# Feed-forward product regrouped over pairs of row tiles with seven half-size block products, precombined weights and resized pools

A Trainium2 kernel in Tile, reviewed for correctness before it was run.

## The reference

~~~python
import numpy as np
import jax
import jax.numpy as jnp
def _softmax(x, axis=-1):
    return jax.nn.softmax(x, axis=axis)
def _gelu(x):
    return jax.nn.gelu(x, approximate=True)
def _silu(x):
    return jax.nn.silu(x)
def _sigmoid(x):
    return jax.nn.sigmoid(x)
def _layernorm(x, axis=-1, eps=1e-05):
    m = jnp.mean(x, axis=axis, keepdims=True)
    v = jnp.var(x, axis=axis, keepdims=True)
    return (x - m) / jnp.sqrt(v + eps)
def _scatter_add(tgt, idx, src, axis=0):
    return tgt.at[idx].add(src)
def _segment_sum(src, seg, n):
    return jax.ops.segment_sum(src, seg, n)
kernel_name = 'mk_xattn_ffn_d1_seqx_r2_b63e39'
def setup_inputs(seed: int=0):
    np.random.seed(seed)
    _w = jnp.asarray
    def _rec_inputs():
        import jax
        import jax.numpy as jnp
        _rk = jax.random.key(seed)
        x = -0.000125 + 0.9999 * jax.random.normal(jax.random.fold_in(_rk, 1), (8, 1024, 1024), jnp.float32)
        _lenS = 1024 - jax.random.randint(jax.random.fold_in(_rk, 7), (8,), 0, max(1, 1024 // 4) + 1, jnp.int32)
        _lenS2 = 64 - jax.random.randint(jax.random.fold_in(_rk, 8), (8,), 0, max(1, 64 // 4) + 1, jnp.int32)
        _ctx_2048P = jax.random.normal(jax.random.fold_in(_rk, 11), (8, 16, 1024), jnp.float32)
        _ctx_2048c = jax.random.dirichlet(jax.random.fold_in(_rk, 511), 0.3 * jnp.ones((16,), jnp.float32), (8, 64))
        _ctx_2048t = jnp.einsum('bsk,bkd->bsd', _ctx_2048c, _ctx_2048P)
        _ctx_2048t = _ctx_2048t * jax.lax.rsqrt(jnp.mean(jnp.square(_ctx_2048t)) + 1e-12) * 0.953939
        ctx_2048 = -0.000514642 + 1.00011 * (_ctx_2048t + 0.3 * jax.random.normal(jax.random.fold_in(_rk, 611), (8, 64, 1024), jnp.float32))
        _validS = jnp.arange(1024)[None, :] < _lenS[:, None]
        _validS2 = jnp.arange(64)[None, :] < _lenS2[:, None]
        _causal = jnp.tril(jnp.ones((1024, 1024), dtype=bool))
        mask_BxS2_bk0 = jnp.logical_not(jnp.broadcast_to(_validS2[:, :], (8, 64)))
        return (x, ctx_2048, mask_BxS2_bk0)
    x, ctx_2048, mask_BxS2_bk0 = _rec_inputs()
    def _L0_xattn_setup():
        import jax, jax.numpy as jnp
        import numpy as np
        key = jax.random.key(seed)
        k1, k2, k3 = jax.random.split(key, 3)
        B, S, D, M = (8, 1024, 1024, 128)
        hidden_states = jax.random.normal(k1, (B, S, D), dtype=jnp.float32)
        memory_tokens = jax.random.normal(k2, (B, M, D), dtype=jnp.float32)
        memory_mask = jax.random.randint(k3, (B, M), 0, 2).astype(jnp.bool_)
        return {'hidden_states': hidden_states, 'memory_tokens': memory_tokens, 'memory_mask': memory_mask}
    _L0_xattn_all = _L0_xattn_setup()
    _L0_xattn_in = {k: v for k, v in _L0_xattn_all.items() if k in ()}
    del _L0_xattn_all
    def _L0_ffn_setup():
        import math
        import jax, jax.numpy as jnp
        import numpy as np
        DIM = 1024
        RANK = 8
        B, T = (4, 2048)
        def _orthogonal(key, n):
            a = jax.random.normal(key, (n, n), dtype=jnp.float32)
            q, r = jnp.linalg.qr(a)
            q = q * jnp.sign(jnp.diagonal(r))[None, :]
            return q
        key = jax.random.key(seed)
        kx, kf = jax.random.split(key)
        x = jax.random.normal(kx, (B, T, DIM), dtype=jnp.float32)
        fkeys = jax.random.split(kf, RANK)
        factors = jnp.stack([_orthogonal(fkeys[r], DIM) * (r + 1) ** (-0.5) for r in range(RANK)])
        bias = jnp.zeros((DIM,), dtype=jnp.float32)
        return {'x': x, 'factors': factors, 'bias': bias}
    _L0_ffn_all = _L0_ffn_setup()
    _L0_ffn_in = {k: v for k, v in _L0_ffn_all.items() if k in ('factors', 'bias')}
    del _L0_ffn_all
    return {'x': x, 'ctx_2048': ctx_2048, 'mask_BxS2_bk0': mask_BxS2_bk0, 'L0_ffn_factors': _L0_ffn_in['factors'], 'L0_ffn_bias': _L0_ffn_in['bias']}
def reference(x, ctx_2048, mask_BxS2_bk0, L0_ffn_factors, L0_ffn_bias):
    import jax
    import jax.numpy as jnp
    def _L0_xattn_ref(hidden_states, memory_tokens, memory_mask):
        import jax, jax.numpy as jnp
        import numpy as np
        B, S, D = hidden_states.shape
        scale = 1.0 / jnp.sqrt(jnp.asarray(D, hidden_states.dtype))
        scores = jnp.einsum('bsd,bmd->bsm', hidden_states, memory_tokens) * scale
        neg_inf = jnp.asarray(-1e+30, scores.dtype)
        scores = jnp.where(memory_mask[:, None, :], scores, neg_inf)
        attn = jax.nn.softmax(scores, axis=-1)
        readout = jnp.einsum('bsm,bmd->bsd', attn, memory_tokens)
        valid_b = jnp.any(memory_mask, axis=-1)
        out = jnp.where(valid_b[:, None, None], readout, jnp.zeros_like(readout))
        return out
    def _L0_ffn_ref(x, factors, bias):
        import math
        import jax, jax.numpy as jnp
        import numpy as np
        DIM = 1024
        RANK = 8
        B, T = (4, 2048)
        def _orthogonal(key, n):
            a = jax.random.normal(key, (n, n), dtype=jnp.float32)
            q, r = jnp.linalg.qr(a)
            q = q * jnp.sign(jnp.diagonal(r))[None, :]
            return q
        rank = factors.shape[0]
        mixed = jnp.einsum('btd,rde->bte', x, factors)
        mixed = mixed / math.sqrt(rank) + bias
        return mixed
    x = x + _L0_xattn_ref(_layernorm(x, axis=-1), ctx_2048, mask_BxS2_bk0)
    x = x + _L0_ffn_ref(_layernorm(x, axis=-1), L0_ffn_factors, L0_ffn_bias)
    return x
_drawn_inputs = setup_inputs
def setup_inputs(seed=0):
    import zlib
    import numpy as np
    out = dict(_drawn_inputs(seed))
    spreads = {'L0_ffn_bias': (0.0, 0.1)}
    factors = {}
    for name, (base, spread) in spreads.items():
        noise = np.random.default_rng([zlib.crc32(name.encode()), seed]).standard_normal(out[name].shape)
        drawn = base * np.exp(spread * noise) if base else spread * noise
        out[name] = jnp.asarray(drawn.astype(out[name].dtype))
    for name, factor in factors.items():
        out[name] = (out[name] * factor).astype(out[name].dtype)
    return out
~~~

## The kernel before

This version passed the check below.

~~~python
import math
from contextlib import ExitStack
import concourse.bass as bass
import concourse.tile as tile
from concourse import mybir
from concourse.bass import ts
from concourse.masks import make_identity
from concourse._compat import with_exitstack
F32 = mybir.dt.float32
AF = mybir.ActivationFunctionType
ALU = mybir.AluOpType
AX = mybir.AxisListType
EPS = 1e-5
NEG = 1e30
AHEAD = 14
@with_exitstack
def kernel_body(
    ctx: ExitStack,
    tc: tile.TileContext,
    x: bass.AP,
    mem: bass.AP,
    mask: bass.AP,
    factors: bass.AP,
    bias: bass.AP,
    out: bass.AP,
):
    nc = tc.nc
    P = 128
    B, S, D = x.shape
    M = mem.shape[1]
    R = factors.shape[0]
    NK = D // P
    NH = D // 512
    NT = B * S // P
    TPB = S // P
    RH = R // 2
    SCALE = 1.0 / math.sqrt(D)
    ISR = 1.0 / math.sqrt(R)
    xf = x.flatten_outer_dims()
    of = out.flatten_outer_dims()
    const = ctx.enter_context(tc.tile_pool(name="const", bufs=1))
    xpool = ctx.enter_context(tc.tile_pool(name="xpool", bufs=AHEAD + 6))
    fpool = ctx.enter_context(tc.tile_pool(name="fpool", bufs=3))
    work = ctx.enter_context(tc.tile_pool(name="work", bufs=2))
    small = ctx.enter_context(tc.tile_pool(name="small", bufs=4))
    ps_t = ctx.enter_context(tc.tile_pool(name="ps_t", bufs=2, space=bass.MemoryType.PSUM))
    ps_s = ctx.enter_context(tc.tile_pool(name="ps_s", bufs=2, space=bass.MemoryType.PSUM))
    ps_m = ctx.enter_context(tc.tile_pool(name="ps_m", bufs=4, space=bass.MemoryType.PSUM))
    ident = const.tile([P, P], F32, name="ident")
    make_identity(nc, ident)
    neghalf = const.tile([P, 1], F32, name="neghalf")
    nc.gpsimd.memset(neghalf, -0.5)
    mask_raw = const.tile([P, B, M], mask.dtype, name="mask_raw")
    nc.scalar.dma_start(
        mask_raw.rearrange("p b m -> p (b m)"),
        mask.rearrange("b m -> (b m)").partition_broadcast(P),
    )
    maskf = const.tile([P, B, M], F32, name="maskf")
    nc.vector.tensor_copy(maskf, mask_raw)
    valid = const.tile([P, B], F32, name="valid")
    nc.vector.tensor_reduce(valid, maskf, AX.X, ALU.max)
    nc.vector.tensor_scalar(maskf, maskf, NEG, -NEG, ALU.mult, ALU.add)
    bias_bc = const.tile([P, D], F32, name="bias_bc")
    nc.scalar.dma_start(bias_bc, bias.partition_broadcast(P))
    w = const.tile([P, NK, D], F32, name="w")
    fview = factors.rearrange("r (k p) e -> k p r e", p=P)
    def add_factors(step: int):
        k, half = divmod(step, 2)
        f = fpool.tile([P, RH, D], F32, tag="f", name=f"f_{step}")
        nc.sync.dma_start(f, fview[k, :, half * RH : (half + 1) * RH, :])
        if half == 0:
            nc.vector.tensor_add(w[:, k, :], f[:, 0, :], f[:, 1, :])
            for r in range(2, RH):
                nc.vector.tensor_add(w[:, k, :], w[:, k, :], f[:, r, :])
        else:
            for r in range(1, RH):
                nc.gpsimd.tensor_add(f[:, 0, :], f[:, 0, :], f[:, r, :])
            nc.vector.tensor_add(w[:, k, :], w[:, k, :], f[:, 0, :])
    def load_memory(b: int):
        m = work.tile([M, D], F32, tag="mem", name=f"mem_{b}")
        nc.scalar.dma_start(m, mem[b])
        pt = ps_t.tile([P, NK, M], F32, tag="tp", name=f"pmem_{b}")
        for k in range(NK):
            nc.tensor.transpose(pt[:, k, :], m[:, ts(k, P)], ident[:M, :M])
        mT = work.tile([P, NK, M], F32, tag="memT", name=f"memT_{b}")
        nc.scalar.copy(mT, pt)
        return m, mT
    def normed_transposed(src, name: str):
        stats = small.tile([P, NH, 6], F32, tag="stats", name=f"st_{name}")
        for n in range(NH):
            nc.vector.bn_stats(stats[:, n, :], src[:, ts(n, 512)])
        mv = small.tile([P, 2], F32, tag="mv", name=f"mv_{name}")
        nc.vector.bn_aggr(mv, stats)
        rstd = small.tile([P, 1], F32, tag="rstd", name=f"rs_{name}")
        nc.gpsimd.tensor_scalar_add(rstd, mv[:, 1:2], EPS)
        nc.gpsimd.tensor_tensor(rstd, rstd, neghalf, ALU.pow)
        h = work.tile([P, D], F32, tag="h", name=f"h_{name}")
        nc.vector.tensor_scalar(h, src, mv[:, 0:1], rstd, ALU.subtract, ALU.mult)
        hT = work.tile([P, NK, P], F32, tag="hT", name=f"hT_{name}", bufs=3)
        for g in range(NK // 4):
            pt = ps_t.tile([P, 4, P], F32, tag="tp", name=f"pt_{name}_{g}")
            for j in range(4):
                nc.tensor.transpose(pt[:, j, :], h[:, ts(4 * g + j, P)], ident)
            nc.scalar.copy(hT[:, 4 * g : 4 * g + 4, :], pt)
        return hT
    def attention(i: int, m, mT):
        b = i // TPB
        xt = xpool.tile([P, D], F32, tag="x", name=f"x_{i}")
        nc.sync.dma_start(xt, xf[ts(i, P), :])
        hT = normed_transposed(xt, f"a{i}")
        sc = ps_s.tile([P, M], F32, tag="s", name=f"sc_{i}")
        for k in range(NK):
            nc.tensor.matmul(sc, hT[:, k, :], mT[:, k, :], start=(k == 0), stop=(k == NK - 1))
        s = small.tile([P, M], F32, tag="sm", name=f"sm_{i}")
        nc.vector.scalar_tensor_tensor(s, sc, SCALE, maskf[:, b, :], ALU.mult, ALU.add)
        nmax = small.tile([P, 1], F32, tag="nmax", name=f"nmax_{i}")
        nc.vector.tensor_reduce(nmax, s, AX.X, ALU.max, negate=True)
        e = small.tile([P, M], F32, tag="e", name=f"e_{i}")
        den = small.tile([P, 1], F32, tag="den", name=f"den_{i}")
        nc.scalar.activation(e, s, AF.Exp, bias=nmax, accum_out=den)
        rden = small.tile([P, 1], F32, tag="rden", name=f"rden_{i}")
        nc.vector.reciprocal(rden, den)
        nc.vector.tensor_mul(rden, rden, valid[:, b : b + 1])
        pe = ps_s.tile([M, P], F32, tag="s", name=f"pe_{i}")
        nc.tensor.transpose(pe, e, ident)
        eT = small.tile([M, P], F32, tag="eT", name=f"eT_{i}")
        nc.scalar.copy(eT, pe)
        for n in range(NH):
            ro = ps_m.tile([P, 512], F32, tag="mm", name=f"ro_{i}_{n}")
            nc.tensor.matmul(ro, eT, m[:, ts(n, 512)], start=True, stop=True)
            nc.vector.scalar_tensor_tensor(
                xt[:, ts(n, 512)], ro, rden, xt[:, ts(n, 512)], ALU.mult, ALU.add
            )
        return xt
    def feed_forward(i: int, xt):
        hT = normed_transposed(xt, f"f{i}")
        nc.gpsimd.tensor_add(xt, xt, bias_bc)
        acc = [ps_m.tile([P, 512], F32, tag="mm", name=f"y_{i}_{n}") for n in range(NH)]
        for k in range(NK):
            for n in range(NH):
                nc.tensor.matmul(
                    acc[n], hT[:, k, :], w[:, k, ts(n, 512)], start=(k == 0), stop=(k == NK - 1)
                )
        for n in range(NH):
            nc.vector.scalar_tensor_tensor(
                xt[:, ts(n, 512)], acc[n], ISR, xt[:, ts(n, 512)], ALU.mult, ALU.add
            )
        nc.gpsimd.dma_start(of[ts(i, P), :], xt)
    NSTEP = 2 * NK
    done = 0
    held = {}
    m = mT = None
    for i in range(NT + AHEAD):
        if i < NT:
            if i % TPB == 0:
                m, mT = load_memory(i // TPB)
            held[i] = attention(i, m, mT)
        upto = NSTEP if i + 1 >= AHEAD else min(NSTEP, i + 1)
        while done < upto:
            add_factors(done)
            done += 1
        if i >= AHEAD:
            feed_forward(i - AHEAD, held.pop(i - AHEAD))
_INS = ["x", "ctx_2048", "mask_BxS2_bk0", "L0_ffn_factors", "L0_ffn_bias"]
_OUTS = [((8, 1024, 1024), "float32")]
def kernel(**inputs):
    import numpy as _np
    import concourse.bacc as _bacc
    import concourse.tile as _tile
    from concourse import mybir as _mybir
    from concourse.bass_utils import run_bass_kernel_spmd as _run
    nc = _bacc.Bacc("TRN2", target_bir_lowering=False, num_devices=1)
    arrays, args = {}, []
    for name in _INS:
        a = _np.ascontiguousarray(inputs[name])
        arrays[f"in_{name}_dram"] = a
        args.append(nc.dram_tensor(f"in_{name}_dram", a.shape, _mybir.dt.from_np(a.dtype), kind="ExternalInput").ap())
    for i, (shape, dtype) in enumerate(_OUTS):
        dt = _mybir.dt.from_np(_np.dtype(dtype))
        args.append(nc.dram_tensor(f"out_{i}_dram", shape, dt, kind="ExternalOutput").ap())
    with _tile.TileContext(nc) as tc:
        kernel_body(tc, *args)
    r = _run(nc, [arrays], core_ids=[0])
    got = tuple(r.results[0][f"out_{i}_dram"] for i in range(len(_OUTS)))
    return got[0]
~~~

## The change

The feed-forward matmul now handles two 128-row tiles together as a 2x2 block product in the Winograd form of Strassen's scheme. It issues seven block products where a direct product of the pair needs eight, which cuts TensorE work. The weight combinations are built once after the factor sum (`t1`, `t3`, `t4`, with T2 written over the B12 quarter of `w`), and the activation combinations are built per pair. PSUM banks `u` and `v` carry shared partial sums that are read out between products. The look-ahead and the x and factor pools shrink to make room for the new buffers.

~~~diff
--- before.py
+++ after.py
@@ -11,9 +11,9 @@
 ALU = mybir.AluOpType
 AX = mybir.AxisListType
 EPS = 1e-5
 NEG = 1e30
-AHEAD = 14
+AHEAD = 12
 @with_exitstack
 def kernel_body(
     ctx: ExitStack,
     tc: tile.TileContext,
@@ -38,10 +38,10 @@
     ISR = 1.0 / math.sqrt(R)
     xf = x.flatten_outer_dims()
     of = out.flatten_outer_dims()
     const = ctx.enter_context(tc.tile_pool(name="const", bufs=1))
-    xpool = ctx.enter_context(tc.tile_pool(name="xpool", bufs=AHEAD + 6))
-    fpool = ctx.enter_context(tc.tile_pool(name="fpool", bufs=3))
+    xpool = ctx.enter_context(tc.tile_pool(name="xpool", bufs=AHEAD + 4))
+    fpool = ctx.enter_context(tc.tile_pool(name="fpool", bufs=2))
     work = ctx.enter_context(tc.tile_pool(name="work", bufs=2))
     small = ctx.enter_context(tc.tile_pool(name="small", bufs=4))
     ps_t = ctx.enter_context(tc.tile_pool(name="ps_t", bufs=2, space=bass.MemoryType.PSUM))
     ps_s = ctx.enter_context(tc.tile_pool(name="ps_s", bufs=2, space=bass.MemoryType.PSUM))
@@ -95,9 +95,9 @@
         nc.gpsimd.tensor_scalar_add(rstd, mv[:, 1:2], EPS)
         nc.gpsimd.tensor_tensor(rstd, rstd, neghalf, ALU.pow)
         h = work.tile([P, D], F32, tag="h", name=f"h_{name}")
         nc.vector.tensor_scalar(h, src, mv[:, 0:1], rstd, ALU.subtract, ALU.mult)
-        hT = work.tile([P, NK, P], F32, tag="hT", name=f"hT_{name}", bufs=3)
+        hT = work.tile([P, NK, P], F32, tag="hT", name=f"hT_{name}", bufs=4)
         for g in range(NK // 4):
             pt = ps_t.tile([P, 4, P], F32, tag="tp", name=f"pt_{name}_{g}")
             for j in range(4):
                 nc.tensor.transpose(pt[:, j, :], h[:, ts(4 * g + j, P)], ident)
@@ -131,22 +131,66 @@
             nc.vector.scalar_tensor_tensor(
                 xt[:, ts(n, 512)], ro, rden, xt[:, ts(n, 512)], ALU.mult, ALU.add
             )
         return xt
-    def feed_forward(i: int, xt):
-        hT = normed_transposed(xt, f"f{i}")
-        nc.gpsimd.tensor_add(xt, xt, bias_bc)
-        acc = [ps_m.tile([P, 512], F32, tag="mm", name=f"y_{i}_{n}") for n in range(NH)]
-        for k in range(NK):
-            for n in range(NH):
+    KH = NK // 2
+    bq = [[w[:, kh * KH : (kh + 1) * KH, ts(nh, 512)] for nh in range(2)] for kh in range(2)]
+    t1 = const.tile([P, KH, 512], F32, name="t1")
+    t3 = const.tile([P, KH, 512], F32, name="t3")
+    t4 = const.tile([P, KH, 512], F32, name="t4")
+    def combine_factors():
+        nc.vector.tensor_sub(t1, bq[0][1], bq[0][0])
+        nc.vector.tensor_sub(t3, bq[1][1], bq[0][1])
+        nc.vector.tensor_sub(bq[0][1], bq[1][1], t1)
+        nc.vector.tensor_sub(t4, bq[1][0], bq[0][1])
+    def feed_forward(i: int, xa, xb):
+        ha = normed_transposed(xa, f"f{i}")
+        hb = normed_transposed(xb, f"f{i + 1}")
+        nc.gpsimd.tensor_add(xa, xa, bias_bc)
+        nc.gpsimd.tensor_add(xb, xb, bias_bc)
+        a11, a12 = ha[:, :KH, :], ha[:, KH:, :]
+        a21, a22 = hb[:, :KH, :], hb[:, KH:, :]
+        s1 = work.tile([P, KH, P], F32, tag="s1", name=f"s1_{i}")
+        nc.vector.tensor_add(s1, a21, a22)
+        s2 = work.tile([P, KH, P], F32, tag="s2", name=f"s2_{i}")
+        nc.vector.tensor_sub(s2, s1, a11)
+        s4 = work.tile([P, KH, P], F32, tag="s4", name=f"s4_{i}")
+        nc.vector.tensor_sub(s4, a12, s2)
+        nc.vector.tensor_sub(a21, a11, a21)
+        s3 = a21
+        banks = {}
+        def product(bank: str, lhs, rhs, first: bool):
+            if first:
+                banks[bank] = ps_m.tile([P, 512], F32, tag="mm", name=f"y{bank}_{i}")
+            for k in range(KH):
                 nc.tensor.matmul(
-                    acc[n], hT[:, k, :], w[:, k, ts(n, 512)], start=(k == 0), stop=(k == NK - 1)
+                    banks[bank],
+                    lhs[:, k, :],
+                    rhs[:, k, :],
+                    start=(first and k == 0),
+                    stop=(k == KH - 1),
+                    skip_group_check=True,
                 )
-        for n in range(NH):
+        def give(bank: str, xt, n: int):
             nc.vector.scalar_tensor_tensor(
-                xt[:, ts(n, 512)], acc[n], ISR, xt[:, ts(n, 512)], ALU.mult, ALU.add
+                xt[:, ts(n, 512)], banks[bank], ISR, xt[:, ts(n, 512)], ALU.mult, ALU.add
             )
-        nc.gpsimd.dma_start(of[ts(i, P), :], xt)
+        product("u", a11, bq[0][0], True)
+        give("u", xa, 0)
+        product("v", s1, t1, True)
+        give("v", xb, 1)
+        product("u", s2, bq[0][1], False)
+        give("u", xa, 1)
+        product("v", s4, bq[1][1], False)
+        give("v", xa, 1)
+        product("u", s3, t3, False)
+        give("u", xb, 1)
+        product("z", a12, bq[1][0], True)
+        give("z", xa, 0)
+        product("u", a22, t4, False)
+        give("u", xb, 0)
+        nc.gpsimd.dma_start(of[ts(i, P), :], xa)
+        nc.gpsimd.dma_start(of[ts(i + 1, P), :], xb)
     NSTEP = 2 * NK
     done = 0
     held = {}
     m = mT = None
@@ -158,10 +202,13 @@
         upto = NSTEP if i + 1 >= AHEAD else min(NSTEP, i + 1)
         while done < upto:
             add_factors(done)
             done += 1
-        if i >= AHEAD:
-            feed_forward(i - AHEAD, held.pop(i - AHEAD))
+            if done == NSTEP:
+                combine_factors()
+        j = i - AHEAD
+        if j >= 0 and j % 2 == 1:
+            feed_forward(j - 1, held.pop(j - 1), held.pop(j))
 _INS = ["x", "ctx_2048", "mask_BxS2_bk0", "L0_ffn_factors", "L0_ffn_bias"]
 _OUTS = [((8, 1024, 1024), "float32")]
 def kernel(**inputs):
     import numpy as _np
~~~

## The check

The check is the build for the chip, then a run in the instruction-level simulator with its race detector on. The run must end, and the outputs must be finite and agree with the reference within bounds. The ways it can end:

A. it passes
B. a data race: two accesses to the same memory (SBUF, PSUM or DRAM) that nothing orders, a PSUM bank conflict among them
C. a semaphore race: a wait that different increments can meet, or an increment or clear that is not ordered with a wait and can change what the wait sees
D. deadlock or hang: instructions wait on each other for ever, whether the build finds the cycle, the simulator stops, or the run times out
E. NaN or inf turns up in an output or on the way
F. wrong values: finite, but they differ from the reference by more than the check allows
G. a read of memory that was never written or still holds another tile's data, or an access out of bounds
H. the build refuses the kernel: no space, an operand or instruction that the hardware rules do not allow, or a check of the builder such as low-precision accumulation
I. the chip stops the program with an error

## The review, before the run

**Space in SBUF (least trusted).** All pools are entered through `ctx.enter_context` and stay open together, so their sizes add. Bytes per partition, rounding each tile to 32:
- `const`: before, ident 512, neghalf 32, mask_raw 512, maskf 2048, valid 32, bias_bc 4096 and w 32768 gave 40000. `t1`, `t3` and `t4` are `[P, KH, 512]` F32, 8192 each. New total 64576.
- `xpool`: `bufs=AHEAD + 4` is 16 slots of 4096, or 65536.
- `fpool`: 2 slots of 16384, or 32768.
- `work`: mem 8192, memT 4096, h 8192, hT with `bufs=4` 16384, and s1, s2, s4 at 2 x 2048 each for 12288. Total 49152. `mem` has only 64 partitions but still reserves its bytes on all 128.
- `small`: four slots each of stats 64, sm 256, e 256, eT 512 and five 32-byte tags, or 4992.

The sum is 217024 bytes, about 211.9 KiB. The Trainium skill's SBUF page gives 224 KiB active less 16 KiB of DMA-descriptor scratch, so about 208 KiB (212992 bytes) is usable. The new version is about 4032 bytes over. Dropping the 32-byte rounding saves only some 600 bytes.

The old version came to 208832 and fitted. The cuts free 32768 (four x slots and one f slot). The additions cost 40960 (24576 + 12288 + 4096 for the fourth hT slot), and only 4160 were spare. With `bufs=3` on hT the total would be 212928, just inside.

**PSUM space.** `ps_t` 2, `ps_s` 2 and `ps_m` 4 make eight banks. `u`, `v` and `z` use three of the four "mm" slots, and earlier `ro` tiles are released by their vector reads. Safe.

**Accumulation.** `start=(first and k == 0)` clears bits once per bank. `u` and `v` lie in different banks, so neither clears the other. Later products add where the bits are set, and `skip_group_check=True` covers resuming after a stop. Each `give` reads the bank between products; Tile orders the next matmul behind that read. Safe.

**Algebra.**
- T1 = B12-B11, T3 = B22-B12 and T2 = B22-T1 (written over B12 after both readers). `t4` = B21-T2, the negated standard T4.
- C11 = P1 + P2, from `u` then `z`.
- C12 = (P1+P6) + (P5+P3).
- C22 = P5 + (P1+P6+P7).
- C21 = P1+P6+P7 + A22·t4, which is correct with the negated sign.

`s3` overwrites `a21` only after `s1` has read it, and no later product needs a21. Float32 cancellation at these magnitudes is mild. Safe.

**Weight order.** At i = 11, `upto` becomes 16, so every factor is added and `combine_factors()` runs once at `done == NSTEP`. The first `feed_forward` is at i = 13. Safe.

**Pairing.** NT = 64 and j runs to 63, so every tile is popped once, and both tiles of a pair are stored. At most 14 x tiles are held in 16 slots. Safe.

**Slots and deadlock.** ha and hb need two of four hT slots. h and tp are consumed within `normed_transposed`. s1, s2 and s4 rotate over two slots with program-order releases. With two f slots each later load waits for the adds of an earlier step. No cycle found.

**Races and semaphores.** There are no hand-written semaphores. The in-place updates of `w`, `a21`, `xa` and `xb` are ordinary tracked accesses. The bias add on GpSimd follows the layernorm reads of the same tile. Safe.

**Uninitialised reads and NaN.** Every combination is fully written before use. The mask and softmax path is unchanged. Safe.

The open question is only whether the allocator's limit is really near 208 KiB; by the count, the build runs out of SBUF before any simulation.

A 0.14, B 0.01, C 0.01, D 0.03, E 0.01, F 0.02, G 0.01, H 0.76, I 0.01
Forecast: H.

## The result

The version was refused by the build.

~~~text
ValueError: Not enough space for pool "small" with 4.875 kb per partition, max_allocated=0 in MemoryType.SB. There was 0.78125 kb per partition left
  Pool allocated at kernel.py:45
  line 229, in kernel: kernel_body(tc, *args)
~~~

## The repair

A later version passed the same check. Against the failing version:

~~~diff
--- before.py
+++ after.py
@@ -12,7 +12,7 @@
 AX = mybir.AxisListType
 EPS = 1e-5
 NEG = 1e30
-AHEAD = 12
+AHEAD = 10
 @with_exitstack
 def kernel_body(
     ctx: ExitStack,
@@ -39,7 +39,7 @@
     xf = x.flatten_outer_dims()
     of = out.flatten_outer_dims()
     const = ctx.enter_context(tc.tile_pool(name="const", bufs=1))
-    xpool = ctx.enter_context(tc.tile_pool(name="xpool", bufs=AHEAD + 4))
+    xpool = ctx.enter_context(tc.tile_pool(name="xpool", bufs=AHEAD + 5))
     fpool = ctx.enter_context(tc.tile_pool(name="fpool", bufs=2))
     work = ctx.enter_context(tc.tile_pool(name="work", bufs=2))
     small = ctx.enter_context(tc.tile_pool(name="small", bufs=4))
@@ -153,7 +153,7 @@
         nc.vector.tensor_add(s1, a21, a22)
         s2 = work.tile([P, KH, P], F32, tag="s2", name=f"s2_{i}")
         nc.vector.tensor_sub(s2, s1, a11)
-        s4 = work.tile([P, KH, P], F32, tag="s4", name=f"s4_{i}")
+        s4 = work.tile([P, KH, P], F32, tag="s4", name=f"s4_{i}", bufs=1)
         nc.vector.tensor_sub(s4, a12, s2)
         nc.vector.tensor_sub(a21, a11, a21)
         s3 = a21
~~~

## Which parts matter

Each of these was run through the same check:

- only the part of the repair at lines 15 to 15 (from `AHEAD = 12`) of the failing version: passed the check
- only the part of the repair at lines 42 to 42 (from `xpool = ctx.enter_context(tc.tile_pool(name="xpool", bufs=AHEAD + 4))`) of the failing version: was refused by the build ("ValueError: Not enough space for pool "work" with 48 kb per partition, max_allocated=0 in MemoryType.SB. There was 44.78125 kb per partition left /   Pool allocated at kernel.py:44 /   line 229, in kernel: kernel_body(tc, *args)")
- only the part of the repair at lines 156 to 156 (from `s4 = work.tile([P, KH, P], F32, tag="s4", name=f"s4_{i}")`) of the failing version: was refused by the build, as before

## Why

The build ran out of SBUF. `small` needs 4.875 kb per partition and 0.78125 kb was left. That is 4992 bytes against 800, a shortfall of 4192.

All SBUF pools are opened with `ctx.enter_context` and stay open together, so their sizes add. Per partition, in bytes, with tiles rounded up to 32:

- `const`: 40000 before. The new `t1`, `t3` and `t4` are each `[P, KH, 512]` in F32, 8192 each, so 64576.
- `xpool`: 16 slots of 4096, 65536.
- `fpool`: 2 slots of 16384, 32768.
- `work`: mem 8192, memT 4096, h 8192, hT 16384 at `bufs=4`, and s1, s2, s4 at 4096 each, 49152.
- `small`: 1248 per slot times 4, 4992.

Two of these match tool text exactly: 4992 is 4.875 kb, and 49152 is the 48 kb for `work` in the second refusal. The first four pools sum to 212032. With the 800 left, that puts the allocator's end at 212832 by this count.

The second refusal gives the same figure. With 17 x slots, `const`, `xpool` and `fpool` come to 166976. Adding the 44.78125 kb left (45856) gives 212832 again.

The version before needed 208832 and fitted with 4000 to spare. The change freed 32768: four x slots and one factor slot. It added 40960: three weight combinations 24576, three activation combinations 12288, and one more hT slot 4096. The net growth of 8192 exceeds the 4000 spare by 4192, the shortfall in the message.

The part runs decide which lines matter.

- `AHEAD = 10` alone passed. `bufs=AHEAD + 4` then gives 14 x slots and frees 8192, which covers 4192 with 4000 left. This is a real cure, since the pools fit. Fourteen slots also serve the schedule: by the code at most `AHEAD + 2`, or 12, x tiles are held at once. All weights are still combined at i = 9, before the first `feed_forward` at i = 11.
- `bufs=AHEAD + 5` alone makes 17 slots and adds 4096. The shortage grows, so the refusal moves forward to `work`. This line does not help; it spends part of what the lower look-ahead freed.
- `bufs=1` on s4 alone frees 2048, which leaves 2144 missing, and the build refused as before.

In the full repair, 15 x slots free 4096 and s4 frees 2048, together 6144, leaving 1952. By this arithmetic `AHEAD = 10` with `AHEAD + 5` but without the s4 line would be 96 bytes short (not run). So the s4 line pays for the extra x slot and is not needed otherwise.

The algebra, accumulation flags and pairing had no part in the fault: the `AHEAD = 10` run leaves them untouched and passes.

Not settled: 212832 is 160 bytes below 208 KiB. Either the allocator's end is that much lower or something outside this count takes 160 bytes. The shortfall of 4192 does not depend on which.

## On a chip

Nothing reached a chip, because the build stopped. The Trainium skill's page on SBUF gives 224 KiB active per partition with 16 KiB of it reserved for DMA-descriptor rings, so about 217024 bytes would fit the physical memory only by using part of that reserve. Harm to the descriptors of the `nc.gpsimd.dma_start` stores is an inference from that page, not run.

## The review in hindsight

The step that decided it was the full sum over pools that are open together, including three 8192-byte constants and tags that inherit `bufs=2`. It gave 217024 against about 212992 and led to H. The sizes it gave for `work` and `small` agree with the tool's figures to the byte.

One flaw is real: "With `bufs=3` on hT the total would be 212928, just inside." This took 208 KiB as the exact limit, although the page says "≈208 KiB". The message shows 4192 missing, and one hT slot frees 4096, so that edit would still be 96 bytes short (not run). The same assumption made the overrun 4032 instead of 4192 and the old spare 4160 instead of 4000. A margin of 64 bytes against an approximate limit should not have been called inside.

## What to carry to other kernels

When a change adds constants or tags and pays for them by cutting slots, sum every pool open at the same time: tile bytes per partition, rounded up, times the `bufs` of each tag, its own where the tile gives one (as hT does here), else the pool's. Compare bytes freed plus the spare of the old version with bytes added before looking at the algorithm; here 32768 freed and 4000 spare against 40960 added decided the build. Treat the usable SBUF of about 208 KiB as approximate, and do not trust a plan that fits by less than a few hundred bytes. The pool named in a refusal need not be the one that grew: here `small`, which the change left alone, was named.
